# A change to a kernel

A Trainium2 kernel in raw Bass. Each change is traced through the code before it is run; then its result is given, and at the end why.

## The inputs

From the reference program:

~~~python
kernel_name = 'mk_prb_d1_jaxref_r4_ad87c6'
~~~

The reference program's inputs, by name, type and shape:

~~~text
L0_attn_x: float32 [2, 2048, 256]
L0_attn_slope_rate: float32 [8, 1, 1]
L0_attn_qkvu_w: float32 [1024, 256]
L0_attn_qkvu_b: float32 [1024]
L0_attn_out_w: float32 [256, 256]
L0_attn_out_b: float32 [256]
L0_attn_theta: float32 [8, 1, 32]
L0_ffn_w_router: float32 [256, 8]
L0_ffn_w1: float32 [8, 256, 1024]
L0_ffn_b1: float32 [8, 1024]
L0_ffn_w2: float32 [8, 1024, 256]
L0_ffn_b2: float32 [8, 256]
~~~

## The kernel

This version passes the check below. Parts that the changes do not touch are left out, as marked.

~~~python
from contextlib import ExitStack
import numpy as np
import concourse.bass as bass
from concourse import mybir
F32 = mybir.dt.float32
F16 = mybir.dt.float16
BF16 = mybir.dt.bfloat16
I32 = mybir.dt.int32
U32 = mybir.dt.uint32
ALU = mybir.AluOpType
ACT = mybir.ActivationFunctionType
AX = mybir.AxisListType
P = 128
BATCH, SEQ, D = 2, 2048, 256
HEADS, HD = 8, 32
EXPERTS, FF = 8, 1024
KC = D // P
CHUNKS = SEQ // P
TILES = BATCH * CHUNKS
FC = FF // P
SORTED = TILES + EXPERTS - 1
ROW = D + 2
NOBODY = 1 << 20
LN_EPS = 1e-5
RMS_EPS = 1e-6
TWO_PI_A = 6.28125
TWO_PI_B = float(2 * np.pi - TWO_PI_A)
ROUND = 1.5 * 2.0 ** 23
PI_IN = 3.1415925
WPIECE = 2048
PIECES = 2 * EXPERTS
KV, RT, Q, U = 0, 512, 520, 776
PCOLS = 4 * D + EXPERTS
XS = 256.0
SLOT = 1792
V_AT, X_AT, COS_AT, SIN_AT, STATE_AT = 512, 768, 1024, 1280, 1536
DISPATCH_STEP = 4
assert TILES == 2 * CHUNKS
PIECE_STEP = {k: min(-(-(k + 1) * WPIECE // SLOT), CHUNKS) + 1 for k in range(PIECES - 2)}
def rows_of(step):
    return range(2 * (step - DISPATCH_STEP), 2 * (step - DISPATCH_STEP) + 2)
def pieces_of(b, step):
    return [k for k in PIECE_STEP if b == BATCH - 1 and PIECE_STEP[k] == step]
PEEL = 6
MOE_PEEL = 7
MOE_ROWS = 8
PADS = SORTED - TILES
def need(engine, sem, count):
    if not isinstance(count, int) or count > 0:
        engine.wait_ge(sem, count)
def live(t, n):
    return not isinstance(t, int) or 0 <= t < n
def steps(eng, n, lead, lag, step):
    pairs = (n - lead - PEEL) // 2
    for t in range(-lead, PEEL):
        step(t, t & 1)
    with eng.Fori(0, pairs) as k:
        step(k * 2 + PEEL, 0)
        step(k * 2 + PEEL + 1, 1)
    for t in range(PEEL + 2 * pairs, n + lag):
        step(t, t & 1)
# ... lines 62 to 74 left out
def view(t, off, cols):
    return t[:, bass.ds(off, cols)]
def build(nc, x, slope, wqkvu, bqkvu, wout, bout, theta, wexp, b1, b2, out, xn_d, sorted_d):
    ctx = ExitStack()
    with ctx:
        def sb(name, cols, dt=F32):
            return ctx.enter_context(nc.sbuf_tensor(name, [P, cols], dt))
        region = sb("region", PIECES * WPIECE)
        at = [0]
        def part(cols):
            at[0] += cols
            return region[:, at[0] - cols:at[0]]
# ... lines 87 to 96 left out
        def state(c):
            return region[:, bass.ds(c * SLOT + STATE_AT, D)]
# ... lines 99 to 160 left out
        ps = [ctx.enter_context(nc.psum_tensor(f"bank{i}", [P, 512], F32)) for i in range(8)]
        xT_bank, kv_bank, lg_bank = (ps[0], ps[5]), (ps[1], ps[6]), (ps[2], ps[7])
        S = {}
        for n in """theta_in const_in wp_in xn_ready xT_psum xhi_ready xlo_ready kv_psum k_act v_ready lg_ready rope_k kT_psum kT_ready
            k_now v_now state_psum state_ready stat var_ready rstd_ready pad_set pad_out q_psum q_act rope_q qT_psum
            q_moved s_psum s_masked w_part w_ready u_psum o_psum o_moved z_ready ms_psum ms_ready rms_ready xb_ready
            y_psum y_ready gp_const angle tab sines mask_part rows bias_t bias_in es_ready
            route_a pad_step route_act route_pe route_b disp_tag ssq_ready tot_ready scale_step scale_ready hi_ready lo_ready
            b_late b1_sum b1_tot xt_psum moe_xhi moe_xlo h_rows_psum h_rows_ready h_psum h_ready hhi_ready hlo_ready ye_psum y_summed ye_ready
            ids_ready""".split():
            S[n] = ctx.enter_context(nc.semaphore(n))
        for n, k in (("x_in", 2), ("xn_out", 2), ("row_out", 2), ("disp_in", 4), ("disp_out", 4), ("w_in", 3),
                     ("xs_in", MOE_ROWS), ("ye_out", 4)):
            S[n] = [ctx.enter_context(nc.semaphore(f"{n}{i}")) for i in range(k)]
        block = ctx.enter_context(nc.Block())
        def piece_in(k):
            return spare[:, :] if k % 3 == 2 else stg[:, (k % 3) * WPIECE:(k % 3 + 1) * WPIECE]
        def piece_parts(k):
            p = region[:, k * WPIECE:(k + 1) * WPIECE].bitcast(F16)
            return p[:, 0:WPIECE], p[:, WPIECE:2 * WPIECE]
        @block.sync
        def _(sp):
            sp.dma_start(stg[:, 0:2 * PCOLS], wqkvu).then_inc(S["wp_in"], 16)
            def load_x(b, i, par):
                if live(i, CHUNKS):
                    g = b * CHUNKS + i
                    need(sp, S["x_in"][par], 8 * (g - par))
                    if b:
                        sp.wait_ge(S["row_out"][par], 8 * (i - par) + 16)
                    sp.dma_start(view(xy, i * D, D), x[bass.ds(g * P, P), :]).then_inc(S["x_in"][par], 16)
            def load_piece(k):
                if k == 2:
                    sp.wait_ge(S["route_b"], 3)
                sp.wait_ge(S["lo_ready"], max(k - 1, 1))
                sp.wait_ge(S["hi_ready"], max(k - 1, 1))
                sp.dma_start(piece_in(k), wexp[:, k * WPIECE:(k + 1) * WPIECE]).then_inc(S["w_in"][k % 3], 16)
            for b in range(BATCH):
                def step_a(t, par, b=b):
                    if not (b and isinstance(t, int) and t < 0):
                        load_x(b, t + 4, par)
                    if live(t, CHUNKS):
                        g = b * CHUNKS + t
                        sp.wait_ge(S["xn_ready"], g + 1)
                        sp.dma_start(xn_d[bass.ds(g * P, P), :], xn[:, par * D:(par + 1) * D]).then_inc(S["xn_out"][par], 16)
                steps(sp, CHUNKS, 4, 0, step_a)
                def step_b(t, par, b=b):
# ... lines 207 to 209 left out
                    if live(i, CHUNKS):
                        g = b * CHUNKS + i
                        need(sp, S["o_psum"], g)
                        sp.dma_start(v_now, view(ring, i * SLOT + V_AT, D)).then_inc(S["v_now"], 16)
                    for k in pieces_of(b, t - 2):
                        if k + 3 < PIECES:
                            load_piece(k + 3)
                    i = t - 4
                    if live(i, CHUNKS):
                        g = b * CHUNKS + i
                        sp.wait_ge(S["y_ready"], g + 1)
                        need(sp, S["row_out"][par], 8 * (g - par))
                        sp.dma_start(out[bass.ds(g * P, P), :], view(xy, i * D, D)).then_inc(S["row_out"][par], 16)
                    if live(t, CHUNKS):
                        g = b * CHUNKS + t
                        need(sp, S["s_psum"], 2 * g)
                        sp.wait_ge(S["kT_ready"], (b + 1) * CHUNKS)
                        sp.dma_start(kT_now, view(ring, t * SLOT, 512)).then_inc(S["k_now"], 16)
                sp.wait_ge(S["v_ready"], (b + 1) * CHUNKS)
                if b < BATCH - 1:
                    steps(sp, CHUNKS, 0, 4, step_b)
                else:
                    load_piece(0)
                    load_piece(1)
                    for t in range(CHUNKS + 4):
                        step_b(t, t & 1)
                        if t == DISPATCH_STEP:
                            load_piece(2)
            for slot in range(4):
                sp.wait_ge(S["disp_out"][slot], 16 * TILES // 4)
            sp.wait_ge(S["pad_out"], 16 * PADS)
            for q in range(2):
                sp.wait_ge(S["row_out"][q], 8 * TILES)
            def load_sorted(t, slot):
                need(sp, S["ye_ready"], t - 6)
                need(sp, S["ids_ready"], t - 6)
                sp.dma_start(moe_rows[slot], sorted_d[bass.ds(t * P, P), :]).then_inc(S["xs_in"][slot], 16)
            moe_steps(sp, 0, load_sorted)
        @block.gpsimd
        def _(gp):
            K = S["gp_const"]
            gp.iota(ini[:, 0:CHUNKS], [[P, CHUNKS]], base=0, channel_multiplier=1).then_inc(K, 1)
            gp.wait_ge(K, 1)
            gp.tensor_copy(pos0[:, :], ini[:, 0:CHUNKS]).then_inc(K, 1)
            gp.memset(halfpi[:, :], float(np.pi / 2)).then_inc(K, 1)
            gp.memset(ident[:, :], 0.0).then_inc(K, 1)
            gp.memset(ones[:, :], 1.0).then_inc(K, 1)
            gp.memset(neghalf[:, :], -0.5).then_inc(K, 1)
            gp.wait_ge(K, 6)
            gp.affine_select(out=ident[:, :], in_=ident[:, :], compare_op=ALU.not_equal, fill=1.0,
                             base=0, pattern=[[-1, P]], channel_multiplier=1).then_inc(K, 1)
            gp.affine_select(out=upper[:, :], in_=ones[:, :], compare_op=ALU.is_gt, fill=0.0,
                             base=0, pattern=[[1, P]], channel_multiplier=-1).then_inc(K, 1)
            gp.wait_ge(K, 8)
            gp.memset(slots[:, :, STATE_AT:STATE_AT + D], 0.0).then_inc(K, 1)
            B = S["bias_t"]
            gp.memset(bias_p[:, :], 0.0).then_inc(B, 1)
            gp.wait_ge(S["bias_in"], 16)
            gp.tensor_copy(bias_part[0], bias_f).then_inc(B, 1)
            gp.wait_ge(B, 2)
            gp.tensor_tensor(bias_f, bias_f, bias_part[0], ALU.subtract).then_inc(B, 1)
            gp.wait_ge(B, 3)
            gp.tensor_copy(bias_part[1], bias_f).then_inc(B, 1)
            gp.wait_ge(B, 4)
            gp.tensor_tensor(bias_f, bias_f, bias_part[1], ALU.subtract).then_inc(B, 1)
            gp.wait_ge(B, 5)
            gp.tensor_copy(bias_part[2], bias_f).then_inc(B, 1)
            gp.wait_ge(S["ssq_ready"], 1)
            gp.partition_all_reduce(tot[:, PIECES:PIECES + 1], ssq[:, PIECES:PIECES + 1], P, bass.bass_isa.ReduceOp.add).then_inc(S["tot_ready"], 1)
            def angles(c):
                gp.tensor_scalar(view(ring, c * SLOT + SIN_AT, D), theta_row, view(pos0, c, 1), None, ALU.mult).then_inc(S["angle"], 1)
            gp.wait_ge(S["theta_in"], 16)
            angles(0)
            def deviation(b, t, par):
                g = b * CHUNKS + t
                need(gp, S["xn_ready"], g - 1)
                gp.wait_ge(S["var_ready"], g + 1)
                gp.tensor_tensor(rstd[:, par:par + 1], vare[:, par:par + 1], neghalf[:, :], ALU.pow).then_inc(S["rstd_ready"], 1)
            deviation(0, 0, 0)
            deviation(0, 1, 1)
            angles(1)
            for t in range(2, CHUNKS):
                deviation(0, t, t & 1)
                angles(t)
            gp.memset(qbd[:, :], 0.0).then_inc(K, 1)
            gp.iota(tag[:, :].bitcast(I32).rearrange("p (t c) -> p t c", c=2)[:, :, 1:2], [[P, TILES], [0, 1]], base=0,
                    channel_multiplier=1).then_inc(K, 1)
            gp.iota(ini[:, :], [[P, SORTED]], base=0, channel_multiplier=0).then_inc(K, 1)
            gp.wait_ge(K, 12)
            gp.tensor_copy(starts[:, :], ini[:, :]).then_inc(K, 1)
            gp.memset(pad_row[:, D:D + 1], 0.0).then_inc(S["pad_set"], 1)
            gp.memset(pad_row[:, D + 1:D + 2].bitcast(I32), NOBODY).then_inc(S["pad_set"], 1)
            gp.wait_ge(S["b1_sum"], 2)
            gp.partition_all_reduce(hsc[:, 8:16], hsc[:, 0:8], P, bass.bass_isa.ReduceOp.add).then_inc(S["b1_tot"], 1)
            def sum_piece(k):
                gp.wait_ge(S["ssq_ready"], k + 2)
                gp.partition_all_reduce(tot[:, k:k + 1], ssq[:, k:k + 1], P, bass.bass_isa.ReduceOp.add).then_inc(S["tot_ready"], 1)
            for b in range(BATCH):
                if b:
                    for t in range(4):
                        deviation(b, t, t & 1)
                    with gp.Fori(0, (CHUNKS - 4) // 2) as k:
                        deviation(b, k * 2 + 4, 0)
                        deviation(b, k * 2 + 5, 1)
                def step_b(t, par, b=b):
                    for k in pieces_of(b, t - 1):
                        sum_piece(k)
                    i = t - 1
                    if live(i, CHUNKS):
                        g = b * CHUNKS + i
                        w = w_now[:, (1 - par) * D:(2 - par) * D]
                        need(gp, S["o_psum"], g - 1)
                        need(gp, S["w_ready"], g)
                        gp.tensor_tensor(w, final_state, state(i + 1),
                                         ALU.subtract).then_inc(S["w_part"], 1)
                        gp.tensor_tensor(w_term, state(i), es_row[:, :], ALU.mult).then_inc(S["w_part"], 1)
                        gp.wait_ge(S["w_part"], 2 * g + 2)
                        gp.tensor_tensor(w, w, w_term, ALU.add).then_inc(S["w_ready"], 1)
                    if live(t, CHUNKS):
                        gp.tensor_tensor(view(xy, t * D, D), view(xy, t * D, D), bout_row, ALU.add).then_inc(S["xb_ready"], 1)
                    i = t - 3
                    if live(i, CHUNKS):
                        g = b * CHUNKS + i
                        q = 1 - par
                        need(gp, S["y_ready"], g - 1)
                        gp.wait_ge(S["ms_ready"], g + 1)
                        gp.tensor_tensor(rms[:, q:q + 1], mse[:, q:q + 1], neghalf[:, :], ALU.pow).then_inc(S["rms_ready"], 1)
                    if b == BATCH - 1 and t >= DISPATCH_STEP:
                        for r in rows_of(t):
                            dst = row_bufs[r % 4]
                            gp.wait_ge(S["disp_in"][r % 4], 16 * (r // 4 + 1))
                            gp.tensor_copy(dst[:, D:D + 2].bitcast(U32), tag[:, 2 * r:2 * r + 2].bitcast(U32)).then_inc(S["disp_tag"], 1)
                            gp.wait_ge(S["disp_tag"], r + 1)
                            gp.indirect_dma_start(sorted_d[:, :], bass.IndirectOffsetOnAxis(ap=posi[:, r:r + 1], axis=0),
                                                  dst, None).then_inc(S["disp_out"][r % 4], 16)
                        n = t - DISPATCH_STEP
                        if n < PADS:
                            gp.wait_ge(S["pad_set"], 2)
                            gp.indirect_dma_start(sorted_d[:, :], bass.IndirectOffsetOnAxis(ap=pad_posi[:, n:n + 1], axis=0),
                                                  pad_row[:, :], None).then_inc(S["pad_out"], 16)
                gp.wait_ge(S["state_ready"], 2 * (b + 1) * CHUNKS)
                gp.wait_ge(S["rows"], 2)
                gp.wait_ge(S["const_in"], 64)
                if b < BATCH - 1:
                    steps(gp, CHUNKS, 0, 3, step_b)
                else:
                    for t in range(CHUNKS + DISPATCH_STEP):
                        if t == DISPATCH_STEP:
                            gp.wait_ge(S["route_b"], 3)
                        if t == CHUNKS + DISPATCH_STEP - 1:
                            for k in range(PIECES - 2, PIECES):
                                sum_piece(k)
                        step_b(t, t & 1)
            for q in range(2):
                gp.wait_ge(S["row_out"][q], 8 * TILES)
            last_row = gp.to_reg(TILES * P - 1)
            for t in range(SORTED):
                slot = t % 4
                gp.wait_ge(S["ye_ready"], t + 1)
                gp.wait_ge(S["ids_ready"], t + 1)
                gp.indirect_dma_start(out[:, :], bass.IndirectOffsetOnAxis(ap=ids[:, slot:slot + 1], axis=0),
                                      moe_y[slot], None, bounds_check=last_row, oob_is_err=False,
                                      compute_op=ALU.add).then_inc(S["ye_out"][slot], 16)
            for slot in range(4):
                gp.wait_ge(S["ye_out"][slot], 16 * len(range(slot, SORTED, 4)))
        @block.scalar
        def _(act):
            C = S["const_in"]
            act.dma_start(theta_row, theta[0:1, :].broadcast_to([P, D])).then_inc(S["theta_in"], 16)
            act.dma_start(bias_f, bqkvu).then_inc(S["bias_in"], 16)
            act.dma_start(slope_bc[:, :], slope[0:1, :].broadcast_to([P, HEADS])).then_inc(C, 16)
            act.dma_start(wo_sb, wout).then_inc(C, 16)
            act.dma_start(bout_row, bout[0:1, :].broadcast_to([P, D])).then_inc(C, 16)
            act.dma_start(b1_cols[:, :], b1).then_inc(C, 16)
            act.wait_ge(C, 64)
            act.activation(es[:, :], slope_bc[:, :], ACT.Exp).then_inc(S["es_ready"], 1)
            act.wait_ge(S["es_ready"], 1)
            act.activation(hsc[:, 0:EXPERTS], es[:, :], ACT.Silu).then_inc(S["es_ready"], 1)
            act.wait_ge(S["wp_in"], 16)
            act.activation(w_hi, stg[:, 0:2 * PCOLS], ACT.Square, accum_out=ssq[:, PIECES:PIECES + 1]).then_inc(S["ssq_ready"], 1)
            act.wait_ge(S["bias_t"], 6)
            for q in range(3):
                act.dma_start(bias_p[32 * q:32 * q + 1, :], bias_part[q]).then_inc(S["bias_in"], 16)
            act.wait_ge(S["scale_ready"], 1)
            act.activation(w_hi, stg[:, 0:2 * PCOLS], ACT.Copy, scale=scale[:, PIECES:PIECES + 1]).then_inc(S["hi_ready"], 1)
            act.wait_ge(S["gp_const"], 3)
            def sines(c, par):
                r, size = angle_now[par], size_now[par]
                act.wait_ge(S["tab"], 5 * c + 5)
                act.activation(size, r, ACT.Abs).then_inc(S["sines"], 1)
                act.wait_ge(S["sines"], 3 * c + 1)
                act.activation(view(ring, c * SLOT + SIN_AT, D), r, ACT.Sin).then_inc(S["sines"], 1)
                act.activation(view(ring, c * SLOT + COS_AT, D), size, ACT.Sin, scale=-1.0, bias=halfpi[:, 0:1]).then_inc(S["sines"], 1)
            def square_piece(k):
                act.wait_ge(S["w_in"][k % 3], 16 * (k // 3 + 1))
                act.activation(piece_parts(k)[0], piece_in(k), ACT.Square,
                               accum_out=ssq[:, k:k + 1]).then_inc(S["ssq_ready"], 1)
            def high_piece(k):
                act.wait_ge(S["scale_ready"], k + 3)
                act.activation(piece_parts(k)[0], piece_in(k), ACT.Copy,
                               scale=scale[:, k:k + 1]).then_inc(S["hi_ready"], 1)
            for b in range(BATCH):
                def step_a(t, par, b=b):
                    if live(t, CHUNKS):
                        g = b * CHUNKS + t
                        act.wait_ge(S["xT_psum"], g + 1)
                        act.activation(view(ring, t * SLOT + X_AT, P).bitcast(F16), xT_bank[par][:, 0:D], ACT.Copy,
                                       scale=XS).then_inc(S["xhi_ready"], 1)
                    i = t - 1
                    if b == 0 and live(i, CHUNKS):
                        sines(i, 1 - par)
                    if live(i, CHUNKS):
                        g = b * CHUNKS + i
                        q = 1 - par
                        act.wait_ge(S["kv_psum"], g + 1)
                        need(act, S["rope_k"], 2 * (g - 1))
                        act.activation(act_k[:, q * D:(q + 1) * D], kv_bank[q][:, 0:D], ACT.Silu, scale=inv_p[:, :]).then_inc(S["k_act"], 1)
                        act.activation(view(ring, i * SLOT + V_AT, D), kv_bank[q][:, D:2 * D], ACT.Copy, scale=inv_p[:, :]).then_inc(S["v_ready"], 1)
                        act.activation(view(logits, g * EXPERTS, EXPERTS), lg_bank[q][:, 0:EXPERTS],
                                       ACT.Copy, scale=inv_p[:, :]).then_inc(S["lg_ready"], 1)
                    i = t - 2
                    if live(i, CHUNKS):
                        g = b * CHUNKS + i
                        act.wait_ge(S["kT_psum"], g + 1)
                        act.activation(view(ring, i * SLOT, 512), ps[3][:, :], ACT.Copy).then_inc(S["kT_ready"], 1)
                if b:
                    act.wait_ge(S["s_psum"], 2 * b * CHUNKS)
                    act.wait_ge(S["o_psum"], b * CHUNKS)
                    act.wait_ge(S["rope_q"], 2 * b * CHUNKS)
                else:
                    act.wait_ge(S["scale_ready"], 2)
                steps(act, CHUNKS, 0, 2, step_a)
                def step_b(t, par, b=b):
                    i = t - 1
                    if live(i, CHUNKS):
                        g = b * CHUNKS + i
                        q = 1 - par
                        act.wait_ge(S["qT_psum"], g + 1)
                        need(act, S["s_psum"], 2 * g)
                        for h in range(2):
                            act.activation(qbd[64 * h:64 * h + 64, :].rearrange("p (a h n) -> p a h n", a=4, h=2)[:, :, h, :],
                                           ps[0][64 * h:64 * h + 64, :].rearrange("p (a n) -> p a n", a=4),
                                           ACT.Copy).then_inc(S["q_moved"], 1)
                        need(act, S["o_psum"], g - 1)
                        act.activation(qT[:, q * 512:(q + 1) * 512], ps[0][:, :], ACT.Copy).then_inc(S["q_moved"], 1)
                    if live(t, CHUNKS):
                        g = b * CHUNKS + t
                        act.wait_ge(S["q_psum"], g + 1)
                        need(act, S["rope_q"], 2 * (g - 1))
                        act.activation(act_k[:, par * D:(par + 1) * D], ps[1 + par][:, 0:D], ACT.Silu, scale=inv_p[:, :]).then_inc(S["q_act"], 1)
                    for k in pieces_of(b, t - 1):
                        high_piece(k)
                    i = t - 2
                    if live(i, CHUNKS):
                        g = b * CHUNKS + i
                        act.wait_ge(S["o_psum"], g + 1)
                        need(act, S["z_ready"], 2 * g)
                        act.activation(oT, ps[5][:, 0:D], ACT.Copy).then_inc(S["o_moved"], 1)
                        need(act, S["ms_psum"], g)
                        act.activation(osq, ps[5][:, 0:D], ACT.Square).then_inc(S["o_moved"], 1)
                    for k in pieces_of(b, t):
                        act.wait_ge(S["o_psum"], b * CHUNKS + t - 1)
                        square_piece(k)
                    if b == BATCH - 1 and t >= DISPATCH_STEP - 1:
                        for r in rows_of(t + 1):
                            need(act, S["disp_out"][r % 4], 16 * (r // 4))
                            act.dma_start(row_bufs[r % 4][:, 0:D], xn_d[r * P:(r + 1) * P, :]).then_inc(S["disp_in"][r % 4], 16)
                act.wait_ge(S["rope_k"], 2 * (b + 1) * CHUNKS)
                act.wait_ge(S["gp_const"], 10)
# ... lines 479 to 524 left out
        def _(dve):
            v = nc.vector
            T = S["tab"]
            def first_statistics(b):
                for t in range(2):
                    statistics(b, t, t)
                    dve.wait_ge(S["stat"], 2 * (b * CHUNKS + t) + 1)
                    variance(b, t, t)
# ... lines 533 to 550 left out
            E = S["scale_step"]
            count = [0]
            def chain(ins):
                count[0] += 1
                ins.then_inc(E, 1)
                dve.wait_ge(E, count[0])
            def power(total, e, up, down, done=None):
                chain(v.tensor_scalar(e, total.bitcast(I32), 23, None, ALU.logical_shift_right))
                chain(v.tensor_scalar(e, e, 3.0, None, ALU.add))
                chain(v.tensor_scalar(e, e, 1, None, ALU.logical_shift_right))
                chain(v.tensor_scalar(up.bitcast(I32), e, -1.0, 206.0, ALU.mult, ALU.add))
                chain(v.tensor_scalar(up.bitcast(I32), up.bitcast(I32), 23, None, ALU.logical_shift_left))
                chain(v.tensor_scalar(e, e, 48.0, None, ALU.add))
                last = v.tensor_scalar(down.bitcast(I32), e, 23, None, ALU.logical_shift_left)
                if done is None:
                    chain(last)
                else:
                    last.then_inc(done, 1)
            def routing(part):
                A, F = S["route_a"], S["pad_step"]
                def cols(a, n):
                    return spare[:, a:a + n]
                def by_tile(ap):
                    return ap.rearrange("p (t e) -> p t e", e=EXPERTS)
                def per_tile(ap):
                    return ap.rearrange("p (t a) -> p t a", a=1).broadcast_to([P, TILES, EXPERTS])
                TE = TILES * EXPERTS
# ... lines 578 to 584 left out
                L = by_tile(logits[:, :])
# ... lines 586 to 624 left out
                if part == 2:
# ... lines 626 to 646 left out
                    dve.wait_ge(A, 22)
                    v.tensor_scalar(exp_of[:, :], passed, float(EXPERTS - 1), None, ALU.min).then_inc(S["route_b"], 1)
                if part == 3:
                    v.tensor_tensor_scan(till, one[:, 0:EXPERTS], count_f, 0.0, ALU.mult, ALU.add).then_inc(F, 1)
# ... lines 651 to 666 left out
                    dve.wait_ge(F, 8)
                    v.tensor_copy(pad_posi[:, :], pad_sum[:, 0:PADS]).then_inc(S["route_b"], 1)
                    dve.wait_ge(S["route_act"], 1)
                    v.reduce_sum(red, by_tile(ex), AX.X).then_inc(A, 1)
                    dve.wait_ge(A, 23)
                    v.reciprocal(tag[:, 0::2], red).then_inc(S["route_b"], 1)
            def statistics(b, t, par):
                g = b * CHUNKS + t
                dve.wait_ge(S["x_in"][par], 8 * (g - par) + 16)
                v.bn_stats(st6[:, 6 * par:6 * par + 6], view(xy, t * D, D)).then_inc(S["stat"], 1)
            def variance(b, t, par):
                g = b * CHUNKS + t
                v.bn_aggr(mv[:, 2 * par:2 * par + 2], st6[:, 6 * par:6 * par + 6]).then_inc(S["stat"], 1)
                dve.wait_ge(S["stat"], 2 * g + 2)
                need(dve, S["rstd_ready"], g - 1)
                v.tensor_scalar(vare[:, par:par + 1], mv[:, 2 * par + 1:2 * par + 2], LN_EPS, None, ALU.add).then_inc(S["var_ready"], 1)
            def rope(src, dst, c, done):
                d4 = dst.rearrange("p (h s d) -> p h s d", h=HEADS, s=2)
                s3 = src.rearrange("p (h d) -> p h d", d=HD)
                for n, at_col in enumerate((COS_AT, SIN_AT)):
                    v.tensor_tensor(d4[:, :, n, :], s3, view(ring, c * SLOT + at_col, D).rearrange("p (h d) -> p h d", d=HD),
                                    ALU.mult).then_inc(done, 1)
            dve.wait_ge(S["tot_ready"], 1)
            pr = slice(PIECES, PIECES + 1)
            power(tot[:, pr], expo[:, pr], scale[:, pr], inv[:, pr])
            v.tensor_scalar(inv_p[:, :], inv[:, pr], 1.0 / XS, None, ALU.mult).then_inc(S["scale_ready"], 1)
            dve.wait_ge(S["gp_const"], 9)
            v.tensor_scalar(ones_s[:, :], ones[:, :], scale[:, pr], XS, ALU.mult, ALU.mult).then_inc(S["scale_ready"], 1)
            first_statistics(0)
            M = S["mask_part"]
            dve.wait_ge(S["es_ready"], 1)
            v.tensor_tensor(zT[:, 0:P], upper[:, :], ident[:, :], ALU.add).then_inc(M, 1)
            v.tensor_scalar(slope_bc[:, :], es[:, :], -1.0, None, ALU.add).then_inc(M, 1)
            dve.wait_ge(M, 2)
            for h in range(HEADS):
                ins = v.tensor_scalar(mask[:, h * P:(h + 1) * P], zT[:, 0:P], slope_bc[:, h:h + 1], 1.0, ALU.mult, ALU.add)
            ins.then_inc(S["rows"], 1)
            v.tensor_copy(es_row[:, :].rearrange("p (h d) -> p h d", d=HD),
                          es[:, :].rearrange("p (h a) -> p h a", a=1).broadcast_to([P, HEADS, HD])).then_inc(S["rows"], 1)
            dve.wait_ge(S["rows"], 2)
            dve.wait_ge(S["const_in"], 64)
            dve.wait_ge(S["es_ready"], 2)
            b1_tot, h_tot, h_up, h_down, s1, s2 = (hsc[:, a * 8:(a + 1) * 8] for a in range(1, 7))
            chain(v.tensor_tensor(b1_sq, b1_cols[:, :], b1_cols[:, :], ALU.mult))
            v.reduce_sum(hsc[:, 0:8], b1_sq.rearrange("p (e f) -> p e f", f=FC), AX.X).then_inc(S["b1_sum"], 2)
            dve.wait_ge(S["hi_ready"], 1)
            v.scalar_tensor_tensor(w_lo, stg[:, 0:2 * PCOLS], scale[:, pr], w_hi, ALU.mult, ALU.subtract).then_inc(S["lo_ready"], 1)
            def scale_piece(k):
                dve.wait_ge(S["tot_ready"], k + 2)
                power(tot[:, k:k + 1], expo[:, k:k + 1], scale[:, k:k + 1], inv[:, k:k + 1], S["scale_ready"])
            def low_piece(k):
                hi, lo = piece_parts(k)
                dve.wait_ge(S["hi_ready"], k + 2)
                v.scalar_tensor_tensor(lo, piece_in(k), scale[:, k:k + 1], hi,
                                       ALU.mult, ALU.subtract).then_inc(S["lo_ready"], 1)
            for b in range(BATCH):
                def step_a(t, par, b=b):
                    i = t + 2
                    measured = live(i, CHUNKS) and not (isinstance(t, int) and i < 2)
                    tables = b == 0 and live(t, CHUNKS)
                    if measured:
                        statistics(b, i, par)
                    if tables:
                        reduce_angles(0, t, par)
                    if measured:
                        dve.wait_ge(S["stat"], 2 * (b * CHUNKS + i) + 1)
                    i = t + 1
                    if live(i, CHUNKS):
                        g = b * CHUNKS + i
                        q = 1 - par
                        dve.wait_ge(S["rstd_ready"], g + 1)
                        need(dve, S["xT_psum"], g - 1)
                        need(dve, S["xn_out"][q], 8 * (g - q))
                        v.tensor_scalar(xn[:, q * D:(q + 1) * D], view(xy, i * D, D), mv[:, 2 * q:2 * q + 1], rstd[:, q:q + 1],
                                        ALU.subtract, ALU.mult).then_inc(S["xn_ready"], 1)
                    if measured:
                        variance(b, t + 2, par)
                    if tables:
                        reduce_angles(1, t, par)
                    if live(t, CHUNKS):
                        g = b * CHUNKS + t
                        xh = view(ring, t * SLOT + X_AT, D).bitcast(F16)
                        dve.wait_ge(S["xhi_ready"], g + 1)
                        v.scalar_tensor_tensor(xh[:, D:2 * D], xT_bank[par][:, 0:D], XS, xh[:, 0:D],
                                               ALU.mult, ALU.subtract).then_inc(S["xlo_ready"], 1)
                    if tables:
                        reduce_angles(2, t, par)
                    i = t - 1
                    if live(i, CHUNKS):
                        g = b * CHUNKS + i
                        q = 1 - par
                        dve.wait_ge(S["k_act"], g + 1)
                        need(dve, S["state_psum"], g - 1)
                        if b == 0:
                            dve.wait_ge(S["sines"], 3 * i + 3)
                        rope(act_k[:, q * D:(q + 1) * D], rot[:, q * 512:(q + 1) * 512], i, S["rope_k"])
                    if tables:
                        reduce_angles(3, t, par)
                    i = t - 2
                    if live(i, CHUNKS):
                        g = b * CHUNKS + i
                        dve.wait_ge(S["state_psum"], g + 1)
                        need(dve, S["state_ready"], 2 * g)
                        for h in range(2):
                            lo, hi = 64 * h, 64 * h + 64
                            one = ps[4][lo:hi, :].rearrange("p (g a c) -> p g a c", g=2, a=4)[:, :, 0:4:3, 32 * h:32 * h + 32]
                            before = region[lo:hi, bass.ds(i * SLOT + STATE_AT, D)].rearrange("p (g a c) -> p g a c", g=2, a=2)[:, :, :, 32 * h:32 * h + 32]
                            after = region[lo:hi, bass.ds((i + 1) * SLOT + STATE_AT, D)].rearrange("p (g a c) -> p g a c", g=2, a=2)[:, :, :, 32 * h:32 * h + 32]
                            v.tensor_tensor(after, one, before, ALU.add).then_inc(S["state_ready"], 1)
                    if tables:
                        reduce_angles(4, t, par)
                if b:
                    dve.wait_ge(S["w_ready"], b * CHUNKS)
                    dve.wait_ge(S["qT_psum"], b * CHUNKS)
                    dve.wait_ge(S["o_psum"], b * CHUNKS)
                steps(dve, CHUNKS, 2, 2, step_a)
                def step_b(t, par, b=b):
                    i = t - 3
                    if live(i, CHUNKS):
                        g = b * CHUNKS + i
                        q = 1 - par
                        dve.wait_ge(S["ms_psum"], g + 1)
                        need(dve, S["rms_ready"], g - 1)
                        v.tensor_scalar(mse[:, q:q + 1], ps[6][:, D:D + 1], 1.0 / D, RMS_EPS, ALU.mult, ALU.add).then_inc(S["ms_ready"], 1)
                    i = t - 2
                    if live(i, CHUNKS):
                        g = b * CHUNKS + i
                        need(dve, S["o_psum"], g - 1)
                        for n in range(2):
                            dve.wait_ge(S["s_psum"], 2 * g + n + 1)
                            v.tensor_tensor(masked[:, par * 1024 + n * 512:par * 1024 + (n + 1) * 512], ps[3 + n][:, :],
                                            mask[:, n * 512:(n + 1) * 512], ALU.mult).then_inc(S["s_masked"], 1)
                    for k in pieces_of(b, t - 1):
                        scale_piece(k)
                    if live(t, CHUNKS):
                        g = b * CHUNKS + t
                        dve.wait_ge(S["q_act"], g + 1)
                        need(dve, S["qT_psum"], g - 1)
                        rope(act_k[:, par * D:(par + 1) * D], rot[:, par * 512:(par + 1) * 512], t, S["rope_q"])
                    i = t - 2
                    if live(i, CHUNKS):
                        g = b * CHUNKS + i
                        dve.wait_ge(S["o_moved"], 2 * g + 1)
                        dve.wait_ge(S["u_psum"], g + 1)
                        need(dve, S["y_psum"], g)
                        for n in range(KC):
                            v.scalar_tensor_tensor(zT[:, n * P:(n + 1) * P], ps[6][:, n * P:(n + 1) * P],
                                                   inv_p[:, :], oT[:, n * P:(n + 1) * P],
                                                   ALU.mult, ALU.mult).then_inc(S["z_ready"], 1)
                    i = t - 3
                    if live(i, CHUNKS):
                        g = b * CHUNKS + i
                        q = 1 - par
                        dve.wait_ge(S["y_psum"], g + 1)
                        dve.wait_ge(S["rms_ready"], g + 1)
                        dve.wait_ge(S["xb_ready"], g + 1)
                        row = view(xy, i * D, D)
                        v.scalar_tensor_tensor(row, ps[7][:, 0:D], rms[:, q:q + 1], row, ALU.mult, ALU.add).then_inc(S["y_ready"], 1)
                    if b < BATCH - 1 and isinstance(t, int) and t == CHUNKS + 1:
                        first_statistics(b + 1)
                    for k in pieces_of(b, t - 1):
                        low_piece(k)
                dve.wait_ge(S["state_psum"], (b + 1) * CHUNKS)
                if b < BATCH - 1:
                    steps(dve, CHUNKS, 0, 3, step_b)
                else:
                    for t in range(CHUNKS + 3):
                        step_b(t, t & 1)
                        for part in {0: (0,), 2: (1,), 3: (2, 3)}.get(t, ()):
                            routing(part)
            dve.wait_ge(S["o_psum"], TILES)
            for k in range(PIECES - 2, PIECES):
                scale_piece(k)
            h_e = expo[:, 0:EXPERTS]
            dve.wait_ge(S["b1_tot"], 1)
            chain(v.scalar_tensor_tensor(h_tot, tot[:, 0:PIECES:2], float(D), b1_tot, ALU.mult, ALU.add))
            chain(v.tensor_scalar(h_tot, h_tot, 2.0, None, ALU.mult))
            power(h_tot, h_e, h_up, h_down)
            chain(v.tensor_tensor(s1, inv[:, 0:PIECES:2], h_up, ALU.mult))
            chain(v.tensor_scalar(s1, s1, 1.0 / XS, None, ALU.mult))
            chain(v.tensor_tensor(s2, inv[:, 1:PIECES:2], h_down, ALU.mult))
            b3 = b1_cols[:, :].rearrange("p (e f) -> p e f", f=FC)
            chain(v.tensor_tensor(b3, b3, h_up.rearrange("p (e a) -> p e a", a=1).broadcast_to([P, EXPERTS, FC]), ALU.mult))
            for k in range(PIECES - 2, PIECES):
                low_piece(k)
            dve.wait_ge(S["b_late"], 16)
            expert = {}
            def load_expert(i, slot):
                expert[slot] = nc.vector.value_load(exp_of[0:1, bass.ds(i, 1)], min_val=0, max_val=EXPERTS - 1)
            def begin(t, m):
                for d in (1, 2, 3, 4):
                    load_expert(t - d, (m - d) % MOE_ROWS)
            def step(t, m):
                i = t - 4
                if live(i, SORTED):
                    e, k, r = expert[(m - 4) % MOE_ROWS], m % 4, (m - 4) % MOE_ROWS
                    dve.wait_ge(S["ye_psum"], i + 1)
                    need(dve, S["ye_ready"], i)
                    v.scalar_tensor_tensor(moe_s, ps[3 + m % 2][:, 0:D], view(s2, e, 1), view(b2_rows, e * D, D),
                                           ALU.mult, ALU.add).then_inc(S["y_summed"], 1)
                    need(dve, S["ye_out"][k], 4 * (i - k))
                    v.tensor_copy(ids[:, k:k + 1], moe_rows[r][:, D + 1:D + 2].bitcast(U32)).then_inc(S["ids_ready"], 1)
                if live(t, SORTED):
                    dve.wait_ge(S["moe_xhi"], t + 1)
                    v.scalar_tensor_tensor(moe_x[m % 2][:, D:2 * D], ps[0][:, 0:D], XS, moe_x[m % 2][:, 0:D],
                                           ALU.mult, ALU.subtract).then_inc(S["moe_xlo"], 1)
                i = t - 2
                if live(i, SORTED):
                    e = expert[(m - 2) % MOE_ROWS]
                    hh = moe_hh[m % 2]
                    for n in range(2):
                        dve.wait_ge(S["h_psum"], 2 * i + n + 1)
                        need(dve, S["hlo_ready"], 2 * i)
                        bias = view(b1_cols, e * FC + 4 * n, 4).rearrange("p (f a) -> p f a", a=1).broadcast_to([P, 4, P])
                        v.scalar_tensor_tensor(moe_h[:, n * 512:(n + 1) * 512].rearrange("p (f n) -> p f n", f=4),
                                               ps[5 + n][:, :].rearrange("p (f n) -> p f n", f=4), view(s1, e, 1), bias,
                                               ALU.mult, ALU.add).then_inc(S["h_ready"], 1)
                    for n in range(2):
                        dve.wait_ge(S["hhi_ready"], 2 * i + n + 1)
                        v.scalar_tensor_tensor(hh[:, 1024 + n * 512:1024 + (n + 1) * 512], moe_h[:, n * 512:(n + 1) * 512], 0.0,
                                               hh[:, n * 512:(n + 1) * 512], ALU.max, ALU.subtract).then_inc(S["hlo_ready"], 1)
                if live(t, SORTED):
                    load_expert(t, m)
            moe_steps(dve, 4, step, begin)
        @block.tensor
        def _(pe):
            mm = nc.tensor.matmul
            pe.wait_ge(S["gp_const"], 8)
            pe.wait_ge(S["const_in"], 64)
            pe.wait_ge(S["bias_in"], 64)
            pe.wait_ge(S["scale_ready"], 2)
            pe.wait_ge(S["lo_ready"], 1)
            def split_mm(dst, pairs, first, last):
                n = 0
                for (sh, sl), (mh, ml) in pairs:
                    for s, m in ((sh, mh), (sl, mh), (sh, ml)):
                        ins = mm(dst, s, m, start=first and n == 0, stop=last and n == 3 * len(pairs) - 1)
                        n += 1
                return ins
            def xpair(off, k):
                x16 = view(ring, off, D).bitcast(F16)
                return x16[:, k * P:(k + 1) * P], x16[:, D + k * P:D + (k + 1) * P]
            def wpair(k, lo, cols):
                return w_hi[:, k * PCOLS + lo:k * PCOLS + lo + cols], w_lo[:, k * PCOLS + lo:k * PCOLS + lo + cols]
            for b in range(BATCH):
                def step_a(t, par, b=b):
                    if live(t, CHUNKS):
                        g = b * CHUNKS + t
                        pe.wait_ge(S["xn_ready"], g + 1)
                        need(pe, S["xlo_ready"], g - 1)
                        for k in range(KC):
                            ins = nc.tensor.transpose(xT_bank[par][:, k * P:(k + 1) * P], xn[:, par * D + k * P:par * D + (k + 1) * P], ident[:, :])
                        ins.then_inc(S["xT_psum"], 1)
                    i = t - 1
                    if live(i, CHUNKS):
                        g = b * CHUNKS + i
                        pe.wait_ge(S["xlo_ready"], g + 1)
                        need(pe, S["lg_ready"], g - 1)
                        kv, lg = kv_bank[1 - par], lg_bank[1 - par]
                        mm(kv[:, :], ones_s[:, :], bias_p[:, 0:512], start=True, stop=False)
                        split_mm(kv[:, :], [(xpair(i * SLOT + X_AT, k), wpair(k, KV, 512)) for k in range(KC)], False, True)
                        split_mm(lg[:, 0:EXPERTS], [(xpair(i * SLOT + X_AT, k), wpair(k, RT, EXPERTS)) for k in range(KC)],
                                 True, True).then_inc(S["kv_psum"], 1)
                    i = t - 2
                    if live(i, CHUNKS):
                        g = b * CHUNKS + i
                        pe.wait_ge(S["rope_k"], 2 * g + 2)
                        need(pe, S["kT_ready"], g)
                        for a in range(4):
                            ins = nc.tensor.transpose(ps[3][:, a * P:(a + 1) * P], rot[:, par * 512 + a * P:par * 512 + (a + 1) * P], ident[:, :])
                        ins.then_inc(S["kT_psum"], 1)
                        pe.wait_ge(S["v_ready"], g + 1)
                        need(pe, S["state_ready"], 2 * g)
                        for a in range(4):
                            ins = mm(ps[4][:, a * P:(a + 1) * P], rot[:, par * 512 + a * P:par * 512 + (a + 1) * P],
                                     view(ring, i * SLOT + V_AT + (a // 2) * P, P), start=True, stop=True)
                        ins.then_inc(S["state_psum"], 1)
                if b:
                    pe.wait_ge(S["q_moved"], 3 * b * CHUNKS)
                    pe.wait_ge(S["q_act"], b * CHUNKS)
                    pe.wait_ge(S["s_masked"], 2 * b * CHUNKS)
                    pe.wait_ge(S["o_moved"], 2 * b * CHUNKS)
                    pe.wait_ge(S["z_ready"], 2 * b * CHUNKS)
# ... lines 950 to 1039 left out
            def load_expert(i, slot):
                expert[slot] = nc.tensor.value_load(exp_of[0:1, bass.ds(i, 1)], min_val=0, max_val=EXPERTS - 1)
            def begin(t, m):
                for d in (1, 2, 3):
                    load_expert(t - d, (m - d) % MOE_ROWS)
# ... lines 1045 to 1090 left out
def kernel(**inputs):
# ... lines 1092 to 1098 left out
    def rows(w, chunks):
        return w.reshape(chunks, P, -1).transpose(1, 0, 2).reshape(P, -1)
# ... lines 1101 to 1112 left out
    args = [nc.dram_tensor(n, a.shape, mybir.dt.from_np(a.dtype), kind="ExternalInput").ap() for n, a in arrays.items()]
    out = nc.dram_tensor("out", (TILES * P, D), F32, kind="ExternalOutput").ap()
    xn_d = nc.dram_tensor("xn_rows", (TILES * P, D), F32).ap()
    sorted_d = nc.dram_tensor("sorted_rows", (SORTED * P, ROW), F32).ap()
# ... lines 1117 to 1120 left out
~~~

## The check

Each version is built for the chip and then run in the instruction-level simulator with its race detector on. The run must end, and the outputs must be finite and agree with the reference within bounds. A version can fail by a data race, a semaphore race, a deadlock, NaN or inf, wrong values, a read of memory that it has not written, or a refusal by the build. The simulator fills memory that was never written with NaN and refuses most reads of bytes that still belong to an earlier tile. The race detector takes semaphore waits and drains, with what follows from them, as order. Queue order serves between TensorE's matmuls and transposes, except in the row-tile case below; on another engine it does not order a compute instruction's write after an earlier compute instruction's read, whatever the distance. It also counts as data races, when nothing orders them, two engines on one PSUM bank and 32-partition quadrant, reads included; two matmuls from different row tiles of one tiling mode into one bank and quadrant; and two Pool instructions in which different Q7 cores both read or both write the same 16 partitions, the cores being counted from each operand's start partition. A wait on an engine's compute instruction covers its earlier compute instructions. Most reads of SBUF or PSUM bytes last written under another tensor's name are refused, padding included.

## Change 1, to the kernel above

~~~diff
--- before.py
+++ after.py
@@ -335,6 +335,8 @@
                         gp.wait_ge(S["ms_ready"], g + 1)
                         gp.tensor_tensor(rms[:, q:q + 1], mse[:, q:q + 1], neghalf[:, :], ALU.pow).then_inc(S["rms_ready"], 1)
                     if b == BATCH - 1 and t >= DISPATCH_STEP:
+                        if t == DISPATCH_STEP:
+                            gp.wait_ge(S["route_b"], 3)
                         for r in rows_of(t):
                             dst = row_bufs[r % 4]
                             gp.wait_ge(S["disp_in"][r % 4], 16 * (r // 4 + 1))
@@ -354,8 +356,6 @@
                     steps(gp, CHUNKS, 0, 3, step_b)
                 else:
                     for t in range(CHUNKS + DISPATCH_STEP):
-                        if t == DISPATCH_STEP:
-                            gp.wait_ge(S["route_b"], 3)
                         if t == CHUNKS + DISPATCH_STEP - 1:
                             for k in range(PIECES - 2, PIECES):
                                 sum_piece(k)
@@ -796,8 +796,6 @@
                             dve.wait_ge(S["s_psum"], 2 * g + n + 1)
                             v.tensor_tensor(masked[:, par * 1024 + n * 512:par * 1024 + (n + 1) * 512], ps[3 + n][:, :],
                                             mask[:, n * 512:(n + 1) * 512], ALU.mult).then_inc(S["s_masked"], 1)
-                    for k in pieces_of(b, t - 1):
-                        scale_piece(k)
                     if live(t, CHUNKS):
                         g = b * CHUNKS + t
                         dve.wait_ge(S["q_act"], g + 1)
@@ -826,6 +824,8 @@
                         first_statistics(b + 1)
                     for k in pieces_of(b, t - 1):
                         low_piece(k)
+                    for k in pieces_of(b, t):
+                        scale_piece(k)
                 dve.wait_ge(S["state_psum"], (b + 1) * CHUNKS)
                 if b < BATCH - 1:
                     steps(dve, CHUNKS, 0, 3, step_b)
~~~

### Trace

1. Hunks in order.
 - Pool `step_b`: `gp.wait_ge(S["route_b"], 3)` is added in the dispatch block at t=4, before the rows loop.
 - Pool outer loop: the same wait leaves the top of t=4.
 - DVE `step_b`: `scale_piece(k)` for `pieces_of(b, t - 1)` leaves the place before `rope`.
 - DVE `step_b` end: `scale_piece(k)` for `pieces_of(b, t)` is added after `low_piece`. It touches `tot`, `expo`, `scale`, `inv`, `tot_ready`, `scale_step`, `scale_ready`.

2. `PIECE_STEP` by hand: k=0 gives ceil(2048/1792)+1=3; k=1..6 give 4..9; k=7 gives 11; k=8..13 give 12..17. DVE runs t=0..18, so scales fall at the ends of steps 3..9 and 11..17. Each piece is scaled once, in order. `scale_ready` still reaches k+3 after piece k.

3. Does scale 0 at the end of DVE step 3 deadlock with routing? It waits `tot_ready`>=2, from Pool's `sum_piece(0)` at the start of Pool step 4. `route_b` reaches 3 only in `routing(3)`, after DVE step 3. With the Pool wait still at the top of t=4 this would be a cycle. It now comes after `sum_piece(0)`, so Pool reaches the reduce without routing.

4. Can Pool finish step 3? It needs `o_psum`>=17 for w of chunk 2 (g=18), and `ms_ready`>=17, issued at the start of DVE step 3. `w_ready` is Pool's own. None depends on the end of DVE step 3.

5. Can Act give `ssq_ready`>=2? `square_piece(0)` at Act step 3 waits `o_psum`>=18 and `w_in[0]`>=16. DVE step 3 already waits `o_moved`>=35, which follows `o_psum`>=18. The second `o_moved` needs `ms_psum`>=17, also awaited by DVE. `high_piece` has nothing at t=3. Piece 0 is loaded before SP's loop. Part of the kernel's Act and PE routing is left out. DVE step 3 already needed `q_act`>=20, and no routing wait lies in the printed code between that `q_act` and the square.

6. A middle trip, t=6, piece 3: DVE end waits `tot_ready`>=5. Pool must finish step 6: w of chunk 5, `ms_ready`>=20 from DVE step 6's start, and rows 4 and 5, whose `disp_in` loads Act issues at step 5. Act's `high_piece(2)` needs `scale_ready`>=5, given at the end of DVE step 5. SP loads piece 3 in step 5 after `lo_ready`>=2, which is `low_piece(0)` in DVE step 4. No cycle.

7. Piece 2 is the odd load: SP issues it after step 4 once `route_b`>=3, and DVE needs it at the end of step 5. Routing ran after step 3; SP step 4 needs `y_ready`>=17 (DVE step 3) and `s_psum`>=40, whose masks come by DVE step 4. It arrives.

8. Last trip, piece 13: DVE end of t=17 waits `tot_ready`>=15, summed at Pool t=18 start. Pool step 17 needs `ms_ready`>=31 and rows 26, 27, loaded by Act step 16. `high_piece(13)` and `low_piece(13)` follow in t=18. Pieces 14 and 15 stay after the loop, in order.

9. Does the later `route_b` wait expose a read? The first use of `posi`, `pad_posi` and the reciprocals in `tag` is in the dispatch block, below the wait. The operations now ahead of it touch `tot[:, 0:1]`, `ssq`, `w_now`, `w_term`, `final_state`, state slots 3 and 4, `es_row`, `xy` chunk 4, `bout_row`, `rms`, `mse` and `neghalf`. Routing's visible scratch is `spare`; part of `routing` is left out.

10. Are Pool neighbours newly unordered? The step 3 `pow` and the all-reduce used to be separated by a wait that implied `rms_ready`. They share no bytes, and every operand starts at partition 0, so the core split agrees.

11. Do the DVE neighbours lose an order? `rope`, z and y carry their own `q_act`, `qT_psum`, `o_moved`, `xb_ready` and `rms_ready` waits. Inside `power`, each `chain` waits on `scale_step`; that same-engine wait is needed, since the Trainium skill says the DRAIN does not secure a read after a write. `expo`, `scale` and `inv` use a fresh column per piece. `low_piece(k-1)` now precedes `scale_piece(k)` and reads column k-1 only.

12. Weighing: no printed line gives a fault. The riskiest new dependency is DVE's wait on `tot_ready`>=2 before routing, and the `route_b` wait placed below `sum_piece(0)` opens it. Unseen routing lines leave a small risk of a race or cycle; the forecast is a pass.

Verdict before the run: it passes the check (chance of passing: 90 in 100).

### Result

The version passed the check.

## Why change 1 passed

A near version deadlocked:

~~~text
DeadlockException: Deadlock detected!
simulate(): machine quiescent with 46 timeline(s) still parked — deadlock:
  core 0 I-1028: parked on SemWait { wait: SyncWait { sync_type: semaphore, id: 155, ant_name: Some("route_b"), wait_mode: sem_ge_imm, wait_value: Some(3), wait_reg: None }, receive_overhead_ns: 8 }
  core 0 I-2147: parked on SemWait { wait: SyncWait { sync_type: semaphore, id: 160, ant_name: Some("scale_ready"), wait_mode: sem_ge_imm, wait_value: Some(3), wait_reg: None }, receive_overhead_ns: 8 }
[cut]
~~~

From that version to this one:

~~~diff
--- before.py
+++ after.py
@@ -336,4 +336,6 @@
                         gp.tensor_tensor(rms[:, q:q + 1], mse[:, q:q + 1], neghalf[:, :], ALU.pow).then_inc(S["rms_ready"], 1)
                     if b == BATCH - 1 and t >= DISPATCH_STEP:
+                        if t == DISPATCH_STEP:
+                            gp.wait_ge(S["route_b"], 3)
                         for r in rows_of(t):
                             dst = row_bufs[r % 4]
@@ -355,6 +357,4 @@
                 else:
                     for t in range(CHUNKS + DISPATCH_STEP):
-                        if t == DISPATCH_STEP:
-                            gp.wait_ge(S["route_b"], 3)
                         if t == CHUNKS + DISPATCH_STEP - 1:
                             for k in range(PIECES - 2, PIECES):
~~~

The new place for `scale_piece(k)` makes DVE wait on Pool at the end of its own step. Piece 0 has `PIECE_STEP` 3, so at the end of step 3 DVE waits for `tot_ready` >= 2. Only then does it run `routing(2)` and `routing(3)`, which complete `route_b` = 3.

Pool gives that count in `sum_piece(0)`, at the start of its step 4. The moved `gp.wait_ge(S["route_b"], 3)` now stands below it, inside the dispatch block, so the sum goes out, DVE passes and routing follows. The wait still precedes the first use of `posi`, `pad_posi` and the routed values in `tag`.

The near version kept the wait at the top of Pool's t == 4. Pool then waited for routing, DVE for `tot_ready`, and neither moved. The message fits: one timeline is parked on `route_b` >= 3, and another on `scale_ready` >= 3, which is `high_piece(0)` on Act waiting for `scale_piece(0)`. The first is likely Pool's wait, although SP's `load_piece(2)` waits for the same value; the printed part of the message names no engine.

The deciding rule comes from the code: each engine takes its waits in program order, so a wait placed before the signal that its own producer needs closes a cycle. In the kernel before the change, `scale_piece(0)` stood in DVE step 4, after routing, which protected the early wait.

The trace in hindsight. The forecast was right. Step 3 decided it: it put `sum_piece(0)` ahead of the moved `route_b` wait and named the cycle that the old position would form, the one the near version's run fits. Step 9 closed the other risk, that routed data is read too early. Steps 5 and 7 leaned on left-out Act and PE lines, for the routing work and for when `s_psum` reaches 40; step 9 leaned on unseen `routing` scratch. The pass settles those doubts for the simulated run. A chip run is not run.

To carry over. When a step's work is moved earlier on one engine, find the engine that must signal it, and check that no wait ahead of that signal depends on something the first engine does only after the moved work. When the wait is then lowered to break the cycle, check that it still stands above the first read it guards.
